# A change to a kernel

A Trainium2 kernel in raw Bass. Each change is traced through the code before it is run; then its result is given, and at the end why.

## The inputs

From the reference program:

~~~python
kernel_name = 'mk_prb_d1_jaxref_r4_eb16c9'
_drawn_inputs = setup_inputs
def setup_inputs(seed: int=0):
    np.random.seed(seed)
    _w = jnp.asarray
    def _L0_attn_setup():
        import jax, jax.numpy as jnp
        import numpy as np
        D_MODEL = 256
        STATE_DIM = 64
        BATCH = 4
        SEQ_LEN = 1024
        key = jax.random.key(seed)
        k_u, k_B, k_C = jax.random.split(key, 3)
        u = jax.random.normal(k_u, (BATCH, SEQ_LEN, D_MODEL), dtype=jnp.float32)
        log_lambda = jnp.linspace(2.94, 4.6, STATE_DIM, dtype=jnp.float32)
        B_w = jax.random.normal(k_B, (STATE_DIM, D_MODEL), dtype=jnp.float32) / np.sqrt(D_MODEL)
        C_w = jax.random.normal(k_C, (D_MODEL, STATE_DIM), dtype=jnp.float32) / np.sqrt(STATE_DIM)
        D = jnp.ones((D_MODEL,), dtype=jnp.float32)
        return {'u': u, 'log_lambda': log_lambda, 'B_w': B_w, 'C_w': C_w, 'D': D}
    _L0_attn_in = _L0_attn_setup()
    def _L0_ffn_setup():
        import jax, jax.numpy as jnp
        import numpy as np
        B, S, D, E, F = (4, 512, 256, 8, 1024)
        MIN_CAPACITY = 4
        def _make_waff():
            g = D // E
            scale = E / D
            w = np.zeros((E, D), np.float32)
            for i in range(E):
                w[i, i * g:(i + 1) * g] = scale
            return jnp.asarray(w)
        key = jax.random.key(seed)
        ks = jax.random.split(key, 6)
        inputs = jax.random.normal(ks[0], (B, S, D), dtype=jnp.float32)
        W1 = jax.random.normal(ks[1], (E, D, F), dtype=jnp.float32) * (1.0 / np.sqrt(D))
        b1 = jnp.zeros((E, F), dtype=jnp.float32)
        W2 = jax.random.normal(ks[2], (E, F, D), dtype=jnp.float32) * (1.0 / np.sqrt(F))
        b2 = jnp.zeros((E, D), dtype=jnp.float32)
        return {'inputs': inputs, 'waff': _make_waff(), 'W1': W1, 'b1': b1, 'W2': W2, 'b2': b2, 'affinity_threshold': jnp.float32(0.5)}
    _L0_ffn_in = _L0_ffn_setup()
    _d = {'L0_attn_u': _L0_attn_in['u'], 'L0_attn_log_lambda': _L0_attn_in['log_lambda'], 'L0_attn_B_w': _L0_attn_in['B_w'], 'L0_attn_C_w': _L0_attn_in['C_w'], 'L0_attn_D': _L0_attn_in['D'], 'L0_ffn_waff': _L0_ffn_in['waff'], 'L0_ffn_W1': _L0_ffn_in['W1'], 'L0_ffn_b1': _L0_ffn_in['b1'], 'L0_ffn_W2': _L0_ffn_in['W2'], 'L0_ffn_b2': _L0_ffn_in['b2'], 'L0_ffn_affinity_threshold': _L0_ffn_in['affinity_threshold']}
    _x0 = _d['L0_attn_u']
    _d['L0_attn_u'] = jax.random.normal(jax.random.fold_in(jax.random.key(seed), 1), (16, 512, 256), dtype=_x0.dtype)
    del _x0
    return _d
def setup_inputs(seed=0):
    import zlib
    import numpy as np
    out = dict(_drawn_inputs(seed))
    spreads = {'L0_attn_D': (1.0, 0.2), 'L0_ffn_b1': (0.0, 0.302), 'L0_ffn_b2': (0.0, 0.1)}
    factors = {}
    for name, (base, spread) in spreads.items():
        noise = np.random.default_rng([zlib.crc32(name.encode()), seed]).standard_normal(out[name].shape)
        drawn = base * np.exp(spread * noise) if base else spread * noise
        out[name] = jnp.asarray(drawn.astype(out[name].dtype))
    for name, factor in factors.items():
        out[name] = (out[name] * factor).astype(out[name].dtype)
    return out
~~~

## The kernel

This version passes the check below. Parts that the changes do not touch are left out, as marked.

~~~python
import concourse.bass as bass
from concourse import mybir
from contextlib import ExitStack
F32 = mybir.dt.float32
F16 = mybir.dt.float16
I32 = mybir.dt.int32
ACT = mybir.ActivationFunctionType
ALU = mybir.AluOpType
AX = mybir.AxisListType
RMAX = bass.bass_isa.ReduceOp.max
P = 128
def moe_ssm_kernel(nc, u, log_lambda, B_w, C_w, D_w, waff, W1, b1, W2, b2, threshold, out, xn_dram, base_dram, num_dram):
    B, S, D = u.shape
    N = B_w.shape[0]
    E, _, F = W1.shape
    Q = S // P
    T = B * Q
    TOKENS = B * S
    K = D // P
    C = F // P
    W = 2 * P
    NT = TOKENS // W + E - 1
    NS = 2 * NT
    PAIRS = B // 2
    UW = K * F
    assert N == 64 and B * E == P and K * F == C * D
    EPS = 1e-5
    XS = 2.0 ** 11
    NEAR = -(2.0 ** -25)
# ... lines 30 to 36 left out
    with ExitStack() as ctx:
        def sb(name, cols, dt=F32, rows=P):
            return ctx.enter_context(nc.sbuf_tensor(name, [rows, cols], dt))
        def sem(name):
            return ctx.enter_context(nc.semaphore(name))
        def part_(t, off, n):
            return t[:, off:off + n]
# ... lines 44 to 47 left out
        ident = sb("ident", P)
        ones = sb("ones", P)
        iota_f = sb("iota_f", P)
        pcol = sb("pcol", 2)
        NE = N + E
        bwt = sb("bwt", K * NE)
        bwk = bwt[:, :].rearrange("p (k n) -> p k n", k=K)
        ct = sb("ct", D)
        d_bc = sb("d_bc", D)
        c_bc = sb("c_bc", D)
# ... lines 58 to 61 left out
        newt = sb("newt", 2 * Q)
        stats = sb("stats", 2 * Q * 6)
        exp_w = sb("exp_w", 2 * E, I32)
        exp_h = sb("exp_h", E, I32)
        tmp_i = sb("tmp_i", 2 * E, I32)
        wnorm = sb("wnorm", E)
        thr_bc = sb("thr_bc", 1)
        mv_s = sb("mv_s", 2 * 4 * Q)
        rstd_s = sb("rstd_s", 2 * 2 * Q)
        ve_s = sb("ve_s", 2 * 2 * Q)
        ratio_all = sb("ratio_all", T)
        wsum = sb("wsum", 4)
        wmax = sb("wmax", 4)
        scale_w = sb("scale_w", 2 * E)
        inv_in = sb("inv_in", E)
        h_scale = sb("h_scale", E)
        inv_out = sb("inv_out", E)
        idx_x = sb("idx_x", 8, I32)
        idx_b = sb("idx_b", 8, I32)
        bits = sb("bits", 8, I32)
        search = sb("search", 8)
        cnt = sb("cnt", 8)
        mv = [part_(mv_s, n * 4 * Q, 4 * Q) for n in range(2)]
        rstd = [part_(rstd_s, n * 2 * Q, 2 * Q) for n in range(2)]
        ve = [part_(ve_s, n * 2 * Q, 2 * Q) for n in range(2)]
        def part(t, off, n):
            return t[:, off:off + n]
        QD = Q * D
        xb = [part(work, n * QD, QD).rearrange("p (q d) -> p q d", q=Q) for n in range(4)]
        xnb = [part(work, (4 + n) * QD, QD).rearrange("p (q d) -> p q d", q=Q) for n in range(2)]
        xnt = [part(work, (6 + n) * QD, QD).rearrange("p (k s) -> p k s", k=K) for n in range(2)]
        hs = [part(work, 8 * QD + n * S, S) for n in range(2)]
        dxn = part(work, 9 * QD, QD).rearrange("p (q d) -> p q d", q=Q)
        iota_i = part(work, 9 * QD + 3 * D, P).bitcast(I32)
        num_rows = part(work, 6 * QD, S)
        idx_all = part(work, 9 * QD + P, NS).bitcast(I32)
        mask_slot = part(work, 9 * QD + P + NS, NS)
        tile_expert = part(work, 9 * QD + P + 2 * NS, NT).bitcast(I32)
# ... lines 100 to 110 left out
        TE = T * E
# ... lines 112 to 128 left out
        HW = C * W
# ... lines 130 to 138 left out
        def g_bank(e):
            return (ps_g[:, 0:2 * D], ps_y[:, 0:2 * D], ps_y[:, 2 * D:4 * D], ps_num[:, 0:2 * D])[e // 2][:, e % 2 * D:(e % 2 + 1) * D]
        def psum(name, cols):
            return ctx.enter_context(nc.psum_tensor(name, [P, cols], F32))
        ps_t = psum("ps_t", 1024)
        ps_bu = psum("ps_bu", 512)
        ps_num = psum("ps_num", 512)
        ps_y = psum("ps_y", 1024)
        ps_s = psum("ps_s", 512)
        ps_g = psum("ps_g", 512)
        bu_bank = [ps_bu, ps_num]
        def y_bank(h, q):
            if h == 0:
                return ps_y[:, q * D:(q + 1) * D]
            return (ps_s, ps_g)[q // 2][:, q % 2 * D:(q % 2 + 1) * D]
        ps_h = [ps_t[:, 0:512], ps_t[:, 512:1024], ps_y[:, 0:512], ps_y[:, 512:1024]]
        CQ = C // 4
        QW = CQ * W
        ps_x = [ps_s, ps_g]
        ps_o = [ps_bu, ps_num]
        s = {n: sem(n) for n in (
            "params_in", "consts", "pe_const", "dve_const", "act_const",
            "x_in0", "x_in1", "x_in2", "x_in3", "w_in0", "w_in1", "w_in2", "w_in3",
            "stats", "std", "rstd_ok", "xn_ok", "xt_ok", "xt_out", "num_ok", "bu_ok", "scan_ok", "y_ok",
            "dx_ok", "base_ok", "xn_out0", "xn_out1", "base_out0", "base_out1", "base_out2", "base_out3",
            "wsum_ok", "wmax_ok", "wscale_ok", "whi_ok", "wlo_ok",
            "dve_chain", "r_pool", "b1_max", "b1_bound", "xnorm_ok", "xroot_ok", "gelu_ok", "gb_ok",
            "g_pe", "g_out", "aff_used", "aff_ok", "aff_t", "oh_ok", "tri_ok", "counts_ok", "z_ok", "exp_ok", "search",
            "key_hi_ok", "hi_found", "key_lo_ok", "lo_found", "e_ok", "tile_no_ok", "planes_ok", "inverse_ok", "idx_ok",
            "kept_ok", "kept_t", "mtok_ok", "kept_e_ok", "kept_inv", "mask_ok",
            "gx0", "gx1", "gb0", "gb1", "sc0", "sc1", "ix", "ib",
            "f_xt", "f_xhi", "f_xlo", "f_h", "f_gelu", "f_hhi", "f_hlo", "f_y", "f_yr", "f_ym", "f_o",
            "gates", "num_out0", "num_out1", "num_back", "num_t", "cleared", "r_dve2", "newton", "wchain", "ratio_c", "ratios_ok")}
        block = ctx.enter_context(nc.Block())
        x_in = [s[f"x_in{n}"] for n in range(4)]
        w_in = [s[f"w_in{n}"] for n in range(4)]
        xn_out = [s[f"xn_out{n}"] for n in range(2)]
        base_out = [s[f"base_out{n}"] for n in range(4)]
        def wait(eng, sm, v):
            if not (isinstance(v, int) and v <= 0):
                eng.wait_ge(sm, v)
        PARAMS = 10 * 16
        PEEL = 4
        assert NT % 2 == 1
        @block.sync
        def _(sp):
            def load(dst, src):
                sp.dma_start(dst, src).then_inc(s["params_in"], 16)
# ... lines 187 to 198 left out
            def number(v, top):
                return v if isinstance(v, int) else sp.snap(v, min_val=0, max_val=top)
            def rows_out(bat, n):
                b = number(bat, B - 1)
                done = bat + 1 if isinstance(bat, int) else sp.snap(bat + 1)
                sp.wait_ge(s["xn_ok"], done)
                sp.dma_start(xn_q[bass.ds(b, 1)].rearrange("a p q d -> (a p) q d"), xnb[n % 2]).then_inc(xn_out[n % 2], 16)
            def base_rows_out(bat, n):
                b = number(bat, B - 1)
                done = bat + 1 if isinstance(bat, int) else sp.snap(bat + 1)
                sp.wait_ge(s["base_ok"], done)
                sp.dma_start(base_q[bass.ds(b, 1)].rearrange("a p q d -> (a p) q d"), xb[n]).then_inc(base_out[n], 16)
            def rows_in(bat, n, left):
                b = number(bat, B - 1)
                left = left if isinstance(left, int) else sp.snap(left)
                sp.wait_ge(base_out[n], left)
                sp.dma_start(xb[n], u_q[bass.ds(b, 1)].rearrange("a p q d -> (a p) q d")).then_inc(x_in[n], 16)
            def num_out(bat, h):
                b = number(bat, B - 1)
                done = bat + 1 if isinstance(bat, int) else sp.snap(bat + 1)
                sp.wait_ge(s["num_ok"], done)
                sp.dma_start(num_q[bass.ds(b, 1)].rearrange("a e s -> (a e) s"), hs[h][N:NE, :]).then_inc(s[f"num_out{h}"], 16)
            def weights_in(e, w, cut_before):
                e_, n = number(e, E - 1), cut_before[1]
                done = cut_before[0] if isinstance(cut_before[0], int) else sp.snap(cut_before[0])
                sp.wait_ge(s["wlo_ok"], done)
                src = (w1_v if w == 0 else w2_v)[bass.ds(e_, 1)].rearrange("a p k f -> (a p) k f")
                sp.dma_start(raw[n].rearrange("p (k f) -> p k f", k=K if w == 0 else C), src).then_inc(w_in[n], 16)
            def turn(i, last=False):
                for pr in range(2):
                    for h in range(2):
                        rows_out(i * 4 + (2 * pr + h), 2 * pr + h)
                    if not last:
                        for w in range(2):
                            weights_in(i * 2 + (pr + 2), w, (i * 4 + (2 * pr + w + 1), 2 * pr + w))
                    for h in range(2):
                        num_out(i * 4 + (2 * pr + h), h)
                    if last and pr == 1:
                        for h in range(2):
                            sp.wait_ge(s[f"num_out{h}"], 16 * (B // 2))
                        sp.wait_ge(s["bu_ok"], B)
                        sp.dma_start(num_rows, num_dram).then_inc(s["num_back"], 16)
                    for h in range(2):
                        base_rows_out(i * 4 + (2 * pr + h), 2 * pr + h)
                    if not last:
                        for h in range(2):
                            rows_in(i * 4 + (2 * pr + 4 + h), 2 * pr + h, i * 16 + 16)
            turn(0)
            with sp.Fori(1, PAIRS // 2 - 1) as i:
                turn(i)
            turn(PAIRS // 2 - 1, last=True)
        @block.gpsimd
        def _(pool):
            g = nc.gpsimd
            link_n = [0]
            def link(ins):
                link_n[0] += 1
                ins.then_inc(s["r_pool"], 1)
                pool.wait_ge(s["r_pool"], link_n[0])
            link(g.memset(ident[:], 1.0))
            link(g.affine_select(out=ident[:], in_=ident[:], compare_op=ALU.is_equal, fill=0.0, base=0,
                                 pattern=[[-1, P]], channel_multiplier=1))
            link(g.memset(ones[:], 1.0))
            link(g.iota(iota_i[:], [[1, P]], base=0, channel_multiplier=0))
            link(g.tensor_copy(iota_f[:], iota_i[:]))
            link(g.iota(iota_i[:, 0:1], [[0, 1]], base=1, channel_multiplier=1))
            g.tensor_copy(pcol[:, 0:1], iota_i[:, 0:1]).then_inc(s["consts"], 1)
            pool.wait_ge(s["consts"], 1)
            def gate(before):
                wait(pool, s["gates"], before)
                g.tensor_tensor(cnt[:, 5:6], ones[:, 0:1], ones[:, 0:1], ALU.add).then_inc(s["gates"], 1)
            def weight_bound(uu, n):
                pool.wait_ge(s["wsum_ok"], uu + 1)
                gate(uu)
                g.partition_all_reduce(wmax[:, n:n + 1], wsum[:, n:n + 1], P, RMAX).then_inc(s["wmax_ok"], 1)
            def turn(i, last=False):
                for pr in range(2):
                    for h in range(2):
                        n = 2 * pr + h
                        bat = i * 4 + n
                        pool.wait_ge(s["xn_ok"], bat + 1)
                        wait(pool, s["dx_ok"], bat * 2)
                        g.tensor_tensor(dxn, xnb[h], d_bc[:].rearrange("p (a d) -> p a d", a=1).to_broadcast([P, Q, D]),
                                        ALU.mult).then_inc(s["dx_ok"], 1)
                        pool.wait_ge(s["dx_ok"], i * 8 + (2 * n + 1))
                        g.tensor_tensor(xb[n], xb[n], dxn, ALU.add).then_inc(s["dx_ok"], 1)
                    if not (last and pr == 1):
                        for w in range(2):
                            weight_bound(i * 4 + (2 * pr + 2 + w), 2 - 2 * pr + w)
            pool.wait_ge(s["params_in"], PARAMS)
            pool.wait_ge(s["pe_const"], 4)
            pool.wait_ge(s["b1_max"], 1)
            g.partition_all_reduce(small[:, 56:64], small[:, 48:56], P, RMAX).then_inc(s["b1_bound"], 1)
            for w in range(2):
                weight_bound(w, w)
            turn(0)
            with pool.Fori(1, PAIRS // 2 - 1) as i:
                turn(i)
            turn(PAIRS // 2 - 1, last=True)
            gx, gb, sc = [s["gx0"], s["gx1"]], [s["gb0"], s["gb1"]], [s["sc0"], s["sc1"]]
            for n in range(2):
                pool.wait_ge(xn_out[n], 16 * (B // 2))
            for n in range(4):
                pool.wait_ge(base_out[n], 16 * (B // 4))
            link(g.tensor_copy(ones16, ones[:]))
            link(g.iota(iota_i[:, 0:T], [[1, Q], [Q, B]], base=0, channel_multiplier=0))
            link(g.tensor_copy(tnum, iota_i[:, 0:T]))
            link(g.tensor_scalar(neg16, ones[:], -1.0, None, ALU.mult))
            g.affine_select(out=tri16, in_=neg16, compare_op=ALU.is_ge, fill=0.0, base=0,
                            pattern=[[-1, P]], channel_multiplier=1).then_inc(s["tri_ok"], 1)
            for quarter in range(4):
                pool.wait_ge(s["e_ok"], 1 + quarter // 2)
                ts = slice(quarter * T // 4, (quarter + 1) * T // 4)
                g.tensor_tensor(v16[:, 1, ts, :], e16[:, ts, :],
                                tnum[:, ts].rearrange("p (t a) -> p t a", a=1).to_broadcast([P, T // 4, NS]),
                                ALU.mult).then_inc(s["tile_no_ok"], 1)
            pool.wait_ge(s["inverse_ok"], 1)
            for p in range(2):
                g.memset(xg[p], 0.0).then_inc(s["cleared"], 1)
            pool.wait_ge(s["cleared"], 2)
            pool.wait_ge(s["idx_ok"], 1)
            bound = pool.to_reg(TOKENS - 1)
            def is_tile(j):
                return not isinstance(j, int) or 0 <= j < NT
            def step(m, r, gate_no):
                t_out, t_base = m - 5, m - 3
                if is_tile(m):
                    wait(pool, s["f_xt"], m - 1)
                    gate(gate_no)
                    g.tensor_copy(idx_x[:, 2 * r:2 * r + 2], idx_all[:, bass.ds(m * 2, 2)]).then_inc(s["ix"], 1)
                    pool.wait_ge(s["ix"], m + 1)
                    gate(gate_no + 1)
                    gate_no = gate_no + 2
                    for h in range(2):
                        g.indirect_dma_start(out=xg[r % 2][:, h * D:(h + 1) * D], out_offset=None, in_=xn_dram,
                                             in_offset=bass.IndirectOffsetOnAxis(
                                                 ap=idx_x[:, 2 * r + h:2 * r + h + 1], axis=0),
                                             bounds_check=bound, oob_is_err=False).then_inc(gx[r % 2], 16)
                rb = (r + 1) % 4
                if is_tile(t_out):
                    pool.wait_ge(s["f_o"], t_out + 1)
                    gate(gate_no)
                    gate_no = gate_no + 1
                if isinstance(m, int) and m == 3:
                    pool.wait_ge(s["mtok_ok"], 1)
                    g.tensor_tensor(e16, e16, mtok.rearrange("p (t a) -> p t a", a=1).to_broadcast([P, T, NS]),
                                    ALU.mult).then_inc(s["kept_e_ok"], 1)
                    pool.wait_ge(s["mask_ok"], 1)
                    for p in range(2):
                        g.memset(bg[p], 0.0).then_inc(s["cleared"], 1)
                    pool.wait_ge(s["cleared"], 4)
                if is_tile(t_base):
                    g.tensor_copy(idx_b[:, 2 * rb:2 * rb + 2], idx_all[:, bass.ds(t_base * 2, 2)]).then_inc(s["ib"], 1)
                if is_tile(t_out):
                    ro = (r + 3) % 4
                    for h in range(2):
                        g.indirect_dma_start(out=out_rows,
                                             out_offset=bass.IndirectOffsetOnAxis(
                                                 ap=idx_b[:, 2 * ro + h:2 * ro + h + 1], axis=0),
                                             in_=og[ro % 2][:, h * D:(h + 1) * D], in_offset=None,
                                             bounds_check=bound, oob_is_err=False).then_inc(sc[ro % 2], 16)
                if is_tile(t_base):
                    pool.wait_ge(s["ib"], t_base + 1)
                    gate(gate_no)
                    gate_no = gate_no + 1
                    for h in range(2):
                        g.indirect_dma_start(out=bg[rb % 2][:, h * D:(h + 1) * D], out_offset=None, in_=base_dram,
                                             in_offset=bass.IndirectOffsetOnAxis(
                                                 ap=idx_b[:, 2 * rb + h:2 * rb + h + 1], axis=0),
                                             bounds_check=bound, oob_is_err=False).then_inc(gb[rb % 2], 16)
                return gate_no
            gates = B
            for m in range(8):
                gates = step(m, m % 4, gates)
            with pool.Fori(2, NT // 4) as i:
                for r in range(4):
                    step(i * 4 + r, r, i * 16 + (gates - 32 + 4 * r))
            gates += 4 * (NT // 4 * 4 - 8)
            for m in range(NT // 4 * 4, NT + 5):
                gates = step(m, m % 4, gates)
            for p in range(2):
                pool.wait_ge(sc[p], 32 * ((NT + 1 - p) // 2))
        @block.scalar
        def _(act):
            a = nc.scalar
            def wload(e, w, slot):
                v = (w1_v if w == 0 else w2_v)[bass.ds(e, 1)].rearrange("a p k f -> (a p) k f")
                dst = raw[slot].rearrange("p (k f) -> p k f", k=K if w == 0 else C)
                act.dma_start(dst, v).then_inc(w_in[slot], 16)
# ... lines 388 to 395 left out
            def deviation(pair, pr):
                act.wait_ge(s["stats"], pair + 1)
                a.activation(rstd[pr], ve[pr], ACT.Sqrt).then_inc(s["std"], 1)
            def high_parts(pair, pr):
                act.wait_ge(s["wscale_ok"], pair + 1)
                for w in range(2):
                    uu = pair * 2 + w
                    a.activation(whi[:, bass.ds(uu * UW, UW)], raw[2 * pr + w], ACT.Copy,
                                 scale=scale_w[:, bass.ds(uu, 1)]).then_inc(s["whi_ok"], 1)
            def weight_sums(pair, pr, loads):
                for w in range(2):
                    n = 2 * pr + w
                    act.wait_ge(w_in[n], loads)
                    a.activation(whi[:, bass.ds((pair * 2 + w) * UW, UW)], raw[n], ACT.Abs,
                                 accum_out=wsum[:, n:n + 1]).then_inc(s["wsum_ok"], 1)
            def turn(i, first=False, last=False):
                for pr in range(2):
                    pair = i * 2 + pr
                    if not (first and pr == 0):
                        high_parts(pair, pr)
                    for h in range(2):
                        for k in range(K):
                            m = (2 * pr + h) * K + k
                            act.wait_ge(s["xt_ok"], i * (4 * K) + (m + 1))
                            if not (first and pr == 0):
                                act.wait_ge(s["bu_ok"], i * 4 + (2 * pr + h - 1))
                            a.copy(xnt[h][:, k, :], ps_t[:, k * S:(k + 1) * S]).then_inc(s["xt_out"], 1)
                    if first and pr == 0:
                        high_parts(pair, pr)
                    if not (last and pr == 1):
                        weight_sums(pair + 1, 1 - pr, i * 16 + 16 * (1 + pr))
                    if last and pr == 1:
                        act.wait_ge(s["xnorm_ok"], 1)
                        a.activation(sq0, xnorm, ACT.Sqrt).then_inc(s["xroot_ok"], 1)
                    for h in range(2):
                        act.wait_ge(s["bu_ok"], i * 4 + (2 * pr + h + 1))
                        if not (first and pr == 0):
                            act.wait_ge(s[f"num_out{h}"], i * 32 + 16 * pr)
                        a.copy(hs[h][N:NE, :], bu_bank[h][N:NE, :]).then_inc(s["num_ok"], 1)
                    if not (last and pr == 1):
                        deviation(pair + 1, 1 - pr)
# ... lines 437 to 447 left out
            def then(ins):
                chain[0] += 1
                ins.then_inc(s["search"], 1)
                act.wait_ge(s["search"], chain[0])
# ... lines 452 to 463 left out
            def split_x(j, p):
                act.wait_ge(s["f_xt"], j + 1)
                if not (isinstance(j, int) and j < 2):
                    act.wait_ge(s["f_h"], (j - 1) * 4)
                a.activation(xhi[p].rearrange("p k t -> p (k t)"), ps_x[p][:, 0:K * W], ACT.Copy,
                             scale=XS).then_inc(s["f_xhi"], 1)
# ... lines 470 to 480 left out
            def step(j, p):
                split_x(j + 1, 1 - p)
                hidden(j)
            split_x(0, 0)
            for j in range(PEEL):
                step(j, j % 2)
            with act.Fori(PEEL // 2, NT // 2) as i:
                for p in range(2):
                    step(i * 2 + p, p)
            hidden(NT - 1)
        @block.tensor
        def _(pe):
# ... lines 493 to 495 left out
            for k in range(K):
                t.transpose(ps_s[:, k * N:(k + 1) * N], st_b[:, k * P:(k + 1) * P], ident[0:N, 0:N])
            last = t.transpose(ps_s[:, 128 + 0:128 + P], st_c[:, 0, :, :].rearrange("p r n -> p (r n)"), ident[:])
            last = t.transpose(ps_s[:, 128 + P:128 + 2 * P], st_c[:, 1, :, :].rearrange("p r n -> p (r n)"), ident[:])
            last.then_inc(s["pe_const"], 1)
            for k in range(K):
                last = t.transpose(ps_s[:, 384 + k * E:384 + (k + 1) * E], st_w[:, k * P:(k + 1) * P], ident[0:E, 0:E])
            last.then_inc(s["pe_const"], 1)
            t.transpose(ps_g[:, 64:64 + E * C], st_b1, ident[0:E * C, 0:E * C]).then_inc(s["pe_const"], 1)
            t.matmul(ps_g[:, 128:128 + D], ones[0:E, :], st_b2, start=True, stop=True).then_inc(s["pe_const"], 1)
            pe.wait_ge(s["dve_const"], 1)
            for k in range(K):
                last = t.matmul(ps_g[:, 0:E], ones[:], watsq[:, k * E:(k + 1) * E], start=(k == 0), stop=(k == K - 1))
            last.then_inc(s["pe_const"], 1)
            def turn(i):
                for pr in range(2):
                    pair = i * 2 + pr
                    for h in range(2):
                        bat = i * 4 + (2 * pr + h)
                        pe.wait_ge(s["xn_ok"], bat + 1)
                        for k in range(K):
                            if not (isinstance(i, int) and i == 0 and pr == 0 and h == 0):
                                pe.wait_ge(s["xt_out"], bat * K + (k + 1 - K))
                            for q in range(Q):
                                last = t.transpose(ps_t[:, k * S + q * P:k * S + (q + 1) * P],
                                                   xnb[h][:, q, k * P:(k + 1) * P], ident[:])
                            last.then_inc(s["xt_ok"], 1)
                    for h in range(2):
                        bat = i * 4 + (2 * pr + h)
                        pe.wait_ge(s["xt_out"], bat * K + K)
                        if not (isinstance(i, int) and i == 0 and pr == 0):
                            pe.wait_ge(s["scan_ok"], bat - 1)
                            pe.wait_ge(s["num_ok"], bat - 1)
                        for k in range(K):
                            last = t.matmul(bu_bank[h][0:NE, :], bwk[:, k, :], xnt[h][:, k, :],
                                            start=(k == 0), stop=(k == K - 1))
                        last.then_inc(s["bu_ok"], 1)
                    for h in range(2):
                        bat = i * 4 + (2 * pr + h)
                        if not (isinstance(i, int) and i == 0 and pr == 0):
                            pe.wait_ge(s["base_ok"], bat - 1)
                        pe.wait_ge(s["scan_ok"], bat + 1)
                        for q in range(Q):
                            last = t.matmul(y_bank(h, q), hs[h][0:N, q * P:(q + 1) * P], ct[0:N, :],
                                            start=True, stop=True)
                        last.then_inc(s["y_ok"], 1)
            pe.wait_ge(s["dve_const"], 2)
            turn(0)
            with pe.Fori(1, PAIRS // 2) as i:
                turn(i)
            pe.wait_ge(s["num_back"], 16)
            pe.wait_ge(s["scan_ok"], B)
            pe.wait_ge(s["num_ok"], B)
            for q in range(Q):
                last = t.transpose(ps_num[:, q * P:(q + 1) * P], num_rows[:, q * P:(q + 1) * P], ident[:])
            last.then_inc(s["num_t"], 1)
            def masked(e):
                for c in range(C):
                    n = e * C + c
                    w2h = whi[:, (2 * e + 1) * UW + c * D:(2 * e + 1) * UW + (c + 1) * D]
                    w2l = wlo[:, (2 * e + 1) * UW + c * D:(2 * e + 1) * UW + (c + 1) * D]
                    gh = gb16[:, n:n + 1].to_broadcast([P, P])
                    gl = gb16[:, E * C + n:E * C + n + 1].to_broadcast([P, P])
                    t.matmul(g_bank(e), gh, w2h, start=(c == 0), stop=False)
                    t.matmul(g_bank(e), gh, w2l, start=False, stop=False)
                    last = t.matmul(g_bank(e), gl, w2h, start=False, stop=(c == C - 1))
                last.then_inc(s["g_pe"], 1)
            pe.wait_ge(s["aff_ok"], 1)
            for q in range(Q):
                t.transpose(ps_t[:, q * P:(q + 1) * P], aff[:, q * P:(q + 1) * P], ident[:])
            t.matmul(ps_t[:, S:S + 1], ones[:], small[:, 16:17], start=True, stop=True).then_inc(s["aff_t"], 1)
            pe.wait_ge(s["gb_ok"], 1)
            pe.wait_ge(s["base_ok"], B)
# ... lines 569 to 571 left out
            t.matmul(ps_s[:, 0:TE], tri16, oh16, start=True, stop=True)
            t.matmul(ps_bu[:, 0:TE], ones16, oh16, start=True, stop=True).then_inc(s["counts_ok"], 1)
            for e in range(1, E):
                masked(e)
# ... lines 576 to 581 left out
            def kept_tokens():
                pe.wait_ge(s["kept_ok"], 1)
                for q in range(Q):
                    last = t.transpose(ps_num[:, q * P:(q + 1) * P], eq_rows[:, q * P:(q + 1) * P], ident[:])
                last.then_inc(s["kept_t"], 1)
# ... lines 587 to 638 left out
            def step(j, p, k):
                rows_t(j + 1, 1 - p, k + p)
                up(j, p)
                if isinstance(j, int) and j == 0:
                    kept_tokens()
                else:
                    down(j - 1, 1 - p)
                if isinstance(j, int) and j == 1:
                    kept_slots()
# ... lines 648 to 657 left out
        def _(dve):
            v = nc.vector
            link_n = [0]
            def link(ins):
                link_n[0] += 1
                ins.then_inc(s["dve_chain"], 1)
                dve.wait_ge(s["dve_chain"], link_n[0])
            def power_of_two(dst, src, n, exps):
                link(v.tensor_scalar(exps, src.bitcast(I32), 23, None, ALU.logical_shift_right))
                link(v.tensor_scalar(exps, exps, -1.0, 268.0, ALU.mult, ALU.add))
                link(v.tensor_scalar(exps, exps, 250.0, 4.0, ALU.min, ALU.max))
                link(v.tensor_scalar(dst.bitcast(I32), exps, 23, None, ALU.logical_shift_left))
            def stats_of(pair, nb, first, between=lambda h: None):
                pr = nb // 2
                for h in range(2):
                    n = nb + h
                    if isinstance(pair, int):
                        dve.wait_ge(x_in[n], 16 * (pair // 2 + 1))
                    else:
                        dve.wait_ge(x_in[n], first)
                    for q in range(Q):
                        c = (h * Q + q) * 6
                        last = v.bn_stats(stats[:, c:c + 6], xb[n][:, q, :])
                    if h == 1:
                        last.then_inc(s["r_dve2"], 1)
                    between(h)
                dve.wait_ge(s["r_dve2"], pair * 2 + 1)
                v.memset(cnt[:, 4:5], 0.0)
                for c in range(2 * Q):
                    last = v.bn_aggr(mv[pr][:, 2 * c:2 * c + 2], stats[:, c * 6:(c + 1) * 6])
                last.then_inc(s["r_dve2"], 1)
                dve.wait_ge(s["r_dve2"], pair * 2 + 2)
                v.tensor_scalar(ve[pr], mv[pr].rearrange("p (t m) -> p t m", m=2)[:, :, 1],
                                EPS, None, ALU.add).then_inc(s["stats"], 1)
            def rstd_of(pair, pr, between=lambda n: None):
                r_ = rstd[pr]
                v_ = ve[pr]
                nw = s["newton"]
                dve.wait_ge(s["std"], pair + 1)
                v.reciprocal(r_, r_).then_inc(nw, 1)
                between(0)
                dve.wait_ge(nw, pair * 5 + 1)
                v.tensor_tensor(newt[:, :], r_, r_, ALU.mult).then_inc(nw, 1)
                between(1)
                dve.wait_ge(nw, pair * 5 + 2)
                v.tensor_tensor(newt[:, :], newt[:, :], v_, ALU.mult).then_inc(nw, 1)
                between(2)
                dve.wait_ge(nw, pair * 5 + 3)
                v.tensor_scalar(newt[:, :], newt[:, :], -0.5, 1.5, ALU.mult, ALU.add).then_inc(nw, 1)
                between(3)
                dve.wait_ge(nw, pair * 5 + 4)
                v.tensor_tensor(r_, r_, newt[:, :], ALU.mult).then_inc(nw, 1)
                dve.wait_ge(nw, pair * 5 + 5)
                v.tensor_tensor(newt[:, :], mv[pr].rearrange("p (t m) -> p t m", m=2)[:, :, 1], r_,
                                ALU.mult).then_inc(s["ratio_c"], 1)
                dve.wait_ge(s["ratio_c"], pair + 1)
                v.tensor_tensor(ratio_all[:, bass.ds(pair * (2 * Q), 2 * Q)], newt[:, :], r_,
                                ALU.mult).then_inc(s["ratios_ok"], 1)
            def weight_scales(pair, pr, steps=False):
                ws = s["wchain"]
                ex = exp_w[:, bass.ds(pair * 2, 2)]
                def step(n):
                    if n == 0:
                        dve.wait_ge(s["wmax_ok"], pair * 2 + 2)
                        v.tensor_scalar(ex, wmax[:, 2 * pr:2 * pr + 2].bitcast(I32), 23, None,
                                        ALU.logical_shift_right).then_inc(ws, 1)
                        return
                    dve.wait_ge(ws, pair * 3 + n)
                    if n == 1:
                        v.tensor_scalar(ex, ex, -1.0, 268.0, ALU.mult, ALU.add).then_inc(ws, 1)
                    elif n == 2:
                        v.tensor_scalar(ex, ex, 250.0, 4.0, ALU.min, ALU.max).then_inc(ws, 1)
                    else:
                        v.tensor_scalar(scale_w[:, bass.ds(pair * 2, 2)].bitcast(I32), ex, 23, None,
                                        ALU.logical_shift_left).then_inc(s["wscale_ok"], 1)
                if steps:
                    return step
                for n in range(4):
                    step(n)
            def low_part(pair, pr, w):
                uu = pair * 2 + w
                dve.wait_ge(s["whi_ok"], uu + 1)
                v.scalar_tensor_tensor(out=wlo[:, bass.ds(uu * UW, UW)], in0=raw[2 * pr + w],
                                       scalar=scale_w[:, bass.ds(uu, 1)], in1=whi[:, bass.ds(uu * UW, UW)],
                                       op0=ALU.mult, op1=ALU.subtract).then_inc(s["wlo_ok"], 1)
            def add_y(bat, n):
                dve.wait_ge(s["y_ok"], bat + 1)
                dve.wait_ge(s["dx_ok"], bat * 2 + 2)
                xf = xb[n].rearrange("p q d -> p (q d)")
                if n % 2 == 0:
                    v.tensor_tensor(xf, ps_y[:, :], xf, ALU.add).then_inc(s["base_ok"], 1)
                else:
                    v.tensor_tensor(xf[:, 0:2 * D], ps_s[:, 0:2 * D], xf[:, 0:2 * D], ALU.add)
                    v.tensor_tensor(xf[:, 2 * D:4 * D], ps_g[:, 0:2 * D], xf[:, 2 * D:4 * D],
                                    ALU.add).then_inc(s["base_ok"], 1)
            def te(x):
                return x.rearrange("p (t e) -> p t e", e=E)
            def bt_(x):
                return x.rearrange("p (t a) -> p t a", a=1).to_broadcast([P, T, E])
            def be_(x):
                return x.rearrange("p (a e) -> p a e", a=1).to_broadcast([P, T, E])
            def square_norms():
                dve.wait_ge(s["ratios_ok"], PAIRS)
                v.tensor_copy(xnorm.rearrange("p (q b) -> p q b", q=Q),
                              ratio_all[:, :].rearrange("p (b q) -> p q b", q=Q)).then_inc(s["xnorm_ok"], 1)
            def norms():
                dve.wait_ge(s["xroot_ok"], 1)
                link(v.tensor_scalar(sq1, sq0, 1e-30, None, ALU.max))
                link(v.reciprocal(ratio, sq1))
                link(v.tensor_tensor(sq1, ratio, xnorm, ALU.mult))
                link(v.tensor_tensor(ratio, sq1, sq0, ALU.add))
                link(v.tensor_scalar(xnorm, ratio, 0.5 * float(D) ** 0.5, None, ALU.mult))
            def denominators():
                link(v.tensor_tensor(te(den), bt_(xnorm), be_(wnorm[:, :]), ALU.mult))
                link(v.tensor_scalar(den, den, 1e-9, None, ALU.add))
            def turn(i, first=False, last=False):
                for pr in range(2):
                    pair = i * 2 + pr
                    if last and pr == 1:
                        square_norms()
                    for h in range(2):
                        n = 2 * pr + h
                        bat = i * 4 + n
                        if not (first and pr == 0):
                            dve.wait_ge(s["xt_ok"], (bat - 1) * K)
                            dve.wait_ge(s["dx_ok"], (bat - 2) * 2 + 1)
                            dve.wait_ge(xn_out[h], pair * 16)
                        for q in range(Q):
                            tt = h * Q + q
                            ins = v.tensor_scalar(xnb[h][:, q, :], xb[n][:, q, :], mv[pr][:, 2 * tt:2 * tt + 1],
                                                  rstd[pr][:, tt:tt + 1], ALU.subtract, ALU.mult)
                        ins.then_inc(s["xn_ok"], 1)
                    if not (first and pr == 0):
                        low_part(pair, pr, 0)
                        low_part(pair, pr, 1)
                    def states(h):
                        dve.wait_ge(s["bu_ok"], i * 4 + (2 * pr + h + 1))
                        v.tensor_tensor_scan(hs[h][0:N, :], lam_c[0:N, :].to_broadcast([N, S]), bu_bank[h][0:N, :], 0.0,
                                             ALU.mult, ALU.add).then_inc(s["scan_ok"], 1)
                    if first and pr == 0:
                        weight_scales(0, 0)
                    if last and pr == 1:
                        norms()
                        states(0)
                        denominators()
                        states(1)
                        link(v.reciprocal(rden, den))
                    else:
                        stats_of(pair + 1, 2 * (1 - pr), i * 16 + 16 * (1 + pr), states)
                    if first and pr == 0:
                        low_part(0, 0, 0)
                        low_part(0, 0, 1)
                    for h in range(2):
                        add_y(i * 4 + (2 * pr + h), 2 * pr + h)
                    if not (last and pr == 1):
                        rstd_of(pair + 1, 1 - pr, weight_scales(pair + 1, 1 - pr, steps=True))
            stats_of(0, 0, None)
            dve.wait_ge(s["pe_const"], 2)
            v.tensor_copy(bwk[:, :, 0:N], ps_s[:, 0:K * N].rearrange("p (k n) -> p k n", k=K))
            v.tensor_copy(ct[:, :], ps_s[:, 128:128 + D])
            link(v.tensor_copy(bwk[:, :, N:NE], ps_s[:, 384:384 + K * E].rearrange("p (k n) -> p k n", k=K)))
            v.tensor_tensor(watsq.rearrange("p (k n) -> p k n", k=K), bwk[:, :, N:NE], bwk[:, :, N:NE], ALU.mult).then_inc(s["dve_const"], 1)
            dve.wait_ge(s["pe_const"], 5)
            dve.wait_ge(s["act_const"], 1)
            link(v.tensor_scalar(lam[:, 2:3], lam[:, 1:2], 1.0, None, ALU.add))
            link(v.reciprocal(lam[:, 3:4], lam[:, 2:3]))
            dve.wait_ge(s["act_const"], 2)
            v.tensor_copy(b1t[:, :], ps_g[:, 64:64 + E * C])
            v.tensor_copy(c_bc[:, :], ps_g[:, 128:128 + D])
            link(v.tensor_scalar(small[:, 8:16], small[:, 0:8], 1e-30, None, ALU.max))
            link(v.reciprocal(small[:, 24:32], small[:, 8:16]))
            link(v.tensor_tensor(small[:, 32:40], small[:, 24:32], ps_g[:, 0:E], ALU.mult))
# ... lines 830 to 832 left out
            dve.wait_ge(s["dve_const"], 2)
            v.tensor_reduce(small[:, 48:56], b1t[:, :].rearrange("p (e c) -> p e c", c=C), AX.X, ALU.max,
                            apply_absolute_value=True).then_inc(s["b1_max"], 1)
            rstd_of(0, 0)
            turn(0, first=True)
# ... lines 838 to 843 left out
            link(v.tensor_tensor(aff, ps_num[:, 0:TE], rden, ALU.mult))
            v.tensor_reduce(small[:, 16:17], aff, AX.X, ALU.add).then_inc(s["aff_ok"], 1)
            dve.wait_ge(s["aff_t"], 1)
            z, cap = small[:, 19:20], small[:, 21:22]
# ... lines 848 to 931 left out
            def half_tile(half):
                ts = slice(half * T // 2, (half + 1) * T // 2)
                v.tensor_tensor(e16[:, ts, :], iota_f[:, 0:NS].rearrange("p (a j) -> p a j", a=1).to_broadcast([P, T // 2, NS]),
                                hi_f[:, ts].rearrange("p (t a) -> p t a", a=1).to_broadcast([P, T // 2, NS]),
                                ALU.is_equal).then_inc(s["e_ok"], 1)
            def place(quarter):
                ts = slice(quarter * T // 4, (quarter + 1) * T // 4)
                v.tensor_tensor(lo16[:, ts, :], iota_f[:, :].rearrange("p (a l) -> p a l", a=1).to_broadcast([P, T // 4, P]),
                                lo_f[:, ts].rearrange("p (t a) -> p t a", a=1).to_broadcast([P, T // 4, P]),
                                ALU.is_equal).then_inc(s["planes_ok"], 1)
# ... lines 942 to 988 left out
            def kept_half_tiles():
                dve.wait_ge(s["kept_t"], 1)
                link(v.tensor_tensor(aff, ps_num[:, 0:S], oh16, ALU.mult))
                v.tensor_reduce(mtok, te(aff), AX.X, ALU.add).then_inc(s["mtok_ok"], 1)
            def kept_by_slot():
                dve.wait_ge(s["kept_inv"], 1)
                v.tensor_copy(mask_slot, ps_num[:, 0:NS]).then_inc(s["mask_ok"], 1)
            def masked_sum():
                for e in range(E):
                    link(v.tensor_tensor(c_bc[:, :], c_bc[:, :], g_bc[:, e * D:(e + 1) * D], ALU.add))
            gb = [s["gb0"], s["gb1"]]
            sc = [s["sc0"], s["sc1"]]
            def x_low(j, p):
                dve.wait_ge(s["f_xhi"], j + 1)
                v.scalar_tensor_tensor(out=xlo[p].rearrange("p k t -> p (k t)"), in0=ps_x[p][:, 0:K * W], scalar=XS,
                                       in1=xhi[p].rearrange("p k t -> p (k t)"), op0=ALU.mult,
                                       op1=ALU.subtract).then_inc(s["f_xlo"], 1)
# ... lines 1006 to 1038 left out
            def step(j, p, k):
                x_low(j + 1, 1 - p)
                if isinstance(j, int) and j == 0:
                    kept_half_tiles()
                if isinstance(j, int) and j == 1:
                    kept_by_slot()
                h_parts(j, p)
                if isinstance(j, int) and j == 1:
                    masked_sum()
                if not (isinstance(j, int) and j < 1):
                    result(j - 1, 1 - p, k - 1 + p)
# ... lines 1050 to 1059 left out
_INS = ["L0_attn_u", "L0_attn_log_lambda", "L0_attn_B_w", "L0_attn_C_w", "L0_attn_D", "L0_ffn_waff",
        "L0_ffn_W1", "L0_ffn_b1", "L0_ffn_W2", "L0_ffn_b2", "L0_ffn_affinity_threshold"]
def kernel(**inputs):
# ... lines 1063 to 1067 left out
    for name in _INS:
# ... lines 1069 to 1072 left out
        args.append(nc.dram_tensor(name, a.shape, F32, kind="ExternalInput").ap())
    shape = inputs["L0_attn_u"].shape
    out = nc.dram_tensor("out", shape, F32, kind="ExternalOutput").ap()
    rows = [shape[0] * shape[1], shape[2]]
    xn = nc.dram_tensor("xn_rows", rows, F32).ap()
    base = nc.dram_tensor("base_rows", rows, F32).ap()
    num = nc.dram_tensor("router_rows", [shape[0] * inputs["L0_ffn_waff"].shape[0], shape[1]], F32).ap()
# ... lines 1080 to 1083 left out
~~~

## The check

Each version is built for the chip and then run in the instruction-level simulator with its race detector on. The run must end, and the outputs must be finite and agree with the reference within bounds. A version can fail by a data race, a semaphore race, a deadlock, NaN or inf, wrong values, a read of memory that it has not written, or a refusal by the build. The simulator fills memory that was never written with NaN and refuses most reads of bytes that still belong to an earlier tile. The race detector takes semaphore waits and drains, with what follows from them, as order. Queue order serves between TensorE's matmuls and transposes, except in the row-tile case below; on another engine it does not order a compute instruction's write after an earlier compute instruction's read, whatever the distance. It also counts as data races, when nothing orders them, two engines on one PSUM bank and 32-partition quadrant, reads included; two matmuls from different row tiles of one tiling mode into one bank and quadrant; and two Pool instructions in which different Q7 cores both read or both write the same 16 partitions, the cores being counted from each operand's start partition. A wait on an engine's compute instruction covers its earlier compute instructions. Most reads of SBUF or PSUM bytes last written under another tensor's name are refused, padding included.

## Change 1, to the kernel above

~~~diff
--- before.py
+++ after.py
@@ -71,7 +71,9 @@
         ve_s = sb("ve_s", 2 * 2 * Q)
         ratio_all = sb("ratio_all", T)
         wsum = sb("wsum", 4)
-        wmax = sb("wmax", 4)
+        wmax = sb("wmax", 2)
+        wdiag = sb("wdiag", 4)
+        wtop = sb("wtop", 4)
         scale_w = sb("scale_w", 2 * E)
         inv_in = sb("inv_in", E)
         h_scale = sb("h_scale", E)
@@ -161,7 +163,7 @@
             "x_in0", "x_in1", "x_in2", "x_in3", "w_in0", "w_in1", "w_in2", "w_in3",
             "stats", "std", "rstd_ok", "xn_ok", "xt_ok", "xt_out", "num_ok", "bu_ok", "scan_ok", "y_ok",
             "dx_ok", "base_ok", "xn_out0", "xn_out1", "base_out0", "base_out1", "base_out2", "base_out3",
-            "wsum_ok", "wmax_ok", "wscale_ok", "whi_ok", "wlo_ok",
+            "wsum_ok", "wsum_t", "wtop_ok", "wdiag_ok", "wmax_ok", "wcopy_ok", "wscale_ok", "whi_ok", "wlo_ok",
             "dve_chain", "r_pool", "b1_max", "b1_bound", "xnorm_ok", "xroot_ok", "gelu_ok", "gb_ok",
             "g_pe", "g_out", "aff_used", "aff_ok", "aff_t", "oh_ok", "tri_ok", "counts_ok", "z_ok", "exp_ok", "search",
             "key_hi_ok", "hi_found", "key_lo_ok", "lo_found", "e_ok", "tile_no_ok", "planes_ok", "inverse_ok", "idx_ok",
@@ -267,10 +269,6 @@
             def gate(before):
                 wait(pool, s["gates"], before)
                 g.tensor_tensor(cnt[:, 5:6], ones[:, 0:1], ones[:, 0:1], ALU.add).then_inc(s["gates"], 1)
-            def weight_bound(uu, n):
-                pool.wait_ge(s["wsum_ok"], uu + 1)
-                gate(uu)
-                g.partition_all_reduce(wmax[:, n:n + 1], wsum[:, n:n + 1], P, RMAX).then_inc(s["wmax_ok"], 1)
             def turn(i, last=False):
                 for pr in range(2):
                     for h in range(2):
@@ -282,15 +280,10 @@
                                         ALU.mult).then_inc(s["dx_ok"], 1)
                         pool.wait_ge(s["dx_ok"], i * 8 + (2 * n + 1))
                         g.tensor_tensor(xb[n], xb[n], dxn, ALU.add).then_inc(s["dx_ok"], 1)
-                    if not (last and pr == 1):
-                        for w in range(2):
-                            weight_bound(i * 4 + (2 * pr + 2 + w), 2 - 2 * pr + w)
             pool.wait_ge(s["params_in"], PARAMS)
             pool.wait_ge(s["pe_const"], 4)
             pool.wait_ge(s["b1_max"], 1)
             g.partition_all_reduce(small[:, 56:64], small[:, 48:56], P, RMAX).then_inc(s["b1_bound"], 1)
-            for w in range(2):
-                weight_bound(w, w)
             turn(0)
             with pool.Fori(1, PAIRS // 2 - 1) as i:
                 turn(i)
@@ -367,7 +360,7 @@
                                                  ap=idx_b[:, 2 * rb + h:2 * rb + h + 1], axis=0),
                                              bounds_check=bound, oob_is_err=False).then_inc(gb[rb % 2], 16)
                 return gate_no
-            gates = B
+            gates = 0
             for m in range(8):
                 gates = step(m, m % 4, gates)
             with pool.Fori(2, NT // 4) as i:
@@ -507,7 +500,13 @@
             for k in range(K):
                 last = t.matmul(ps_g[:, 0:E], ones[:], watsq[:, k * E:(k + 1) * E], start=(k == 0), stop=(k == K - 1))
             last.then_inc(s["pe_const"], 1)
-            def turn(i):
+            def weight_bound(pair, pr, bank):
+                pe.wait_ge(s["wsum_ok"], pair * 2 + 2)
+                t.transpose(bank[0:2, 0:P], wsum[:, 2 * pr:2 * pr + 2], ident[:]).then_inc(s["wsum_t"], 1)
+                pe.wait_ge(s["wdiag_ok"], pair + 1)
+                t.matmul(bank[:, S:S + 2], ones[0:2, :], wdiag[0:2, 2 * pr:2 * pr + 2],
+                         start=True, stop=True).then_inc(s["wmax_ok"], 1)
+            def turn(i, last=False):
                 for pr in range(2):
                     pair = i * 2 + pr
                     for h in range(2):
@@ -517,9 +516,9 @@
                             if not (isinstance(i, int) and i == 0 and pr == 0 and h == 0):
                                 pe.wait_ge(s["xt_out"], bat * K + (k + 1 - K))
                             for q in range(Q):
-                                last = t.transpose(ps_t[:, k * S + q * P:k * S + (q + 1) * P],
+                                done = t.transpose(ps_t[:, k * S + q * P:k * S + (q + 1) * P],
                                                    xnb[h][:, q, k * P:(k + 1) * P], ident[:])
-                            last.then_inc(s["xt_ok"], 1)
+                            done.then_inc(s["xt_ok"], 1)
                     for h in range(2):
                         bat = i * 4 + (2 * pr + h)
                         pe.wait_ge(s["xt_out"], bat * K + K)
@@ -527,22 +526,27 @@
                             pe.wait_ge(s["scan_ok"], bat - 1)
                             pe.wait_ge(s["num_ok"], bat - 1)
                         for k in range(K):
-                            last = t.matmul(bu_bank[h][0:NE, :], bwk[:, k, :], xnt[h][:, k, :],
+                            done = t.matmul(bu_bank[h][0:NE, :], bwk[:, k, :], xnt[h][:, k, :],
                                             start=(k == 0), stop=(k == K - 1))
-                        last.then_inc(s["bu_ok"], 1)
+                        done.then_inc(s["bu_ok"], 1)
                     for h in range(2):
                         bat = i * 4 + (2 * pr + h)
                         if not (isinstance(i, int) and i == 0 and pr == 0):
                             pe.wait_ge(s["base_ok"], bat - 1)
                         pe.wait_ge(s["scan_ok"], bat + 1)
                         for q in range(Q):
-                            last = t.matmul(y_bank(h, q), hs[h][0:N, q * P:(q + 1) * P], ct[0:N, :],
-                                            start=True, stop=True)
-                        last.then_inc(s["y_ok"], 1)
+                            done = t.matmul(y_bank(h, q), hs[h][0:N, q * P:(q + 1) * P], ct[0:N, :],
+                                               start=True, stop=True)
+                        done.then_inc(s["y_ok"], 1)
+                    if not (last and pr == 1):
+                        pe.wait_ge(s["xt_out"], (i * 4 + 2 * pr + 2) * K)
+                        weight_bound(pair + 1, 1 - pr, ps_t)
             pe.wait_ge(s["dve_const"], 2)
+            weight_bound(0, 0, ps_y)
             turn(0)
-            with pe.Fori(1, PAIRS // 2) as i:
+            with pe.Fori(1, PAIRS // 2 - 1) as i:
                 turn(i)
+            turn(PAIRS // 2 - 1, last=True)
             pe.wait_ge(s["num_back"], 16)
             pe.wait_ge(s["scan_ok"], B)
             pe.wait_ge(s["num_ok"], B)
@@ -713,13 +717,20 @@
                 dve.wait_ge(s["ratio_c"], pair + 1)
                 v.tensor_tensor(ratio_all[:, bass.ds(pair * (2 * Q), 2 * Q)], newt[:, :], r_,
                                 ALU.mult).then_inc(s["ratios_ok"], 1)
-            def weight_scales(pair, pr, steps=False):
+            def weight_scales(pair, pr, bank, steps=False):
                 ws = s["wchain"]
                 ex = exp_w[:, bass.ds(pair * 2, 2)]
                 def step(n):
                     if n == 0:
-                        dve.wait_ge(s["wmax_ok"], pair * 2 + 2)
-                        v.tensor_scalar(ex, wmax[:, 2 * pr:2 * pr + 2].bitcast(I32), 23, None,
+                        dve.wait_ge(s["wsum_t"], pair + 1)
+                        v.tensor_reduce(wmax[0:2, pr:pr + 1], bank[0:2, 0:P], AX.X, ALU.max).then_inc(s["wtop_ok"], 1)
+                        dve.wait_ge(s["wtop_ok"], pair + 1)
+                        v.tensor_scalar(wdiag[0:2, 2 * pr:2 * pr + 2], ident[0:2, 0:2], wmax[0:2, pr:pr + 1], None,
+                                        ALU.mult).then_inc(s["wdiag_ok"], 1)
+                        dve.wait_ge(s["wmax_ok"], pair + 1)
+                        v.tensor_copy(wtop[:, 2 * pr:2 * pr + 2], bank[:, S:S + 2]).then_inc(s["wcopy_ok"], 1)
+                        dve.wait_ge(s["wcopy_ok"], pair + 1)
+                        v.tensor_scalar(ex, wtop[:, 2 * pr:2 * pr + 2].bitcast(I32), 23, None,
                                         ALU.logical_shift_right).then_inc(ws, 1)
                         return
                     dve.wait_ge(ws, pair * 3 + n)
@@ -795,7 +806,7 @@
                         v.tensor_tensor_scan(hs[h][0:N, :], lam_c[0:N, :].to_broadcast([N, S]), bu_bank[h][0:N, :], 0.0,
                                              ALU.mult, ALU.add).then_inc(s["scan_ok"], 1)
                     if first and pr == 0:
-                        weight_scales(0, 0)
+                        weight_scales(0, 0, ps_y)
                     if last and pr == 1:
                         norms()
                         states(0)
@@ -810,7 +821,7 @@
                     for h in range(2):
                         add_y(i * 4 + (2 * pr + h), 2 * pr + h)
                     if not (last and pr == 1):
-                        rstd_of(pair + 1, 1 - pr, weight_scales(pair + 1, 1 - pr, steps=True))
+                        rstd_of(pair + 1, 1 - pr, weight_scales(pair + 1, 1 - pr, ps_t, steps=True))
             stats_of(0, 0, None)
             dve.wait_ge(s["pe_const"], 2)
             v.tensor_copy(bwk[:, :, 0:N], ps_s[:, 0:K * N].rearrange("p (k n) -> p k n", k=K))
~~~

### Trace

1. Hunks in order.
 - SBUF: `wmax` 4 columns become 2; new `wdiag` and `wtop`, 4 columns each.
 - Semaphores: new `wsum_t`, `wtop_ok`, `wdiag_ok`, `wcopy_ok`.
 - Pool: `weight_bound` (wait `wsum_ok`, `gate(uu)`, all-reduce into `wmax`) is removed with both call sites.
 - Pool: `gates = B` becomes `gates = 0`.
 - PE: new `weight_bound(pair, pr, bank)`, a transpose into `bank[0:2, 0:P]` and a matmul into `bank[:, S:S+2]`.
 - PE: `turn` gains `last`; the local `last` becomes `done`. A `weight_bound` on `ps_t` ends each pair, one on `ps_y` precedes `turn(0)`, and the loop is `Fori(1, 3)` plus a final turn.
 - DVE: `weight_scales` takes a bank; step 0 becomes reduce, diagonal, copy, exponent shift. Two call sites pass `ps_y` and `ps_t`.

2. Numbers: B=16, S=512, D=256, E=8, Q=4, K=2, PAIRS=8, PAIRS//2=4, NT=39. `ps_t` and `ps_y` are 1024 fp32 columns, two 2 KiB banks each, so `bank[0:2, 0:128]` is in the first bank and `bank[:, 512:514]` in the second. `ps_y` is created with 1024 columns, so column 514 is inside it. The declared SBUF columns grow by 24 bytes a partition; the total cannot be formed because allocations are left out. The semaphore list comes to about 104 names, below the 256 on the core, of which some are reserved.

3. Is the arithmetic the old one? The transpose takes `wsum[:, 2pr:2pr+2]`, [128,2], against `ident[:]` [128,128] and gives [2,128]: row w holds weight w's partition sums. The reduce gives `wmax[w, pr]`. `wdiag` is the 2x2 identity times that per-partition scalar. With `ones[0:2, :]` as lhsT, out[m, n] = sum over k of wdiag[k, n] = the maximum of weight n, on all 128 partitions. The sums are of absolute values, so positive, and only the exponent is used. This equals the old all-reduce.

4. Operand legality. The matmul has K=2, M=128, N=2, fp32, both operands starting at partition 0; `ones[0:E, :]` with K=8 has the same form. The fp32 transpose writes fp32 into PSUM. The reduce and the copy each take one PSUM input. The diagonal has `ident` and a [2,1] scalar, both SBUF and both at partition 0, so no quadrant mismatch. `wtop` is bitcast from SBUF. All are permitted for their engines.

5. First reads. `wmax[0:2, pr]` is written by the reduce before its read, with `wtop_ok` waited. `wdiag[0:2, 2pr:2pr+2]` is written whole before PE's wait on `wdiag_ok`. `wtop` is copied on 128 partitions, all of which the M=128 matmul wrote. `ident` on DVE is a new read: DVE has waited for `pe_const` 5, whose PE transposes consume `ident`. PE's own first wait is in left-out lines 493 to 495, but those transposes needed it already.

6. Semaphore counts. `wsum_ok` gives 2 per pair; PE waits `pair * 2 + 2`: 2 for pair 0, 16 for pair 7. The other new ones and `wmax_ok` give 1 per pair and are waited at `pair + 1`: 1 up to 8. PE calls `weight_bound` once before the turns, then with pair+1 = 1..7, skipped at `last and pr == 1`. DVE calls `weight_scales(0, 0, ps_y)` and then pair+1 = 1..7 under the same condition. In turn 1 (i=1, pr=0) PE uses pair 3, slot 1; DVE uses pair 3, `1 - pr` = 1. `wchain` still rises by 3 per pair. Each semaphore has one incrementing engine.

7. Does start-up deadlock? PE stops at `weight_bound(0, 0, ps_y)` until `wsum_ok` 2, then `wdiag_ok` 1, before any x transpose. ACT's first `weight_sums` is in left-out lines; the removed Pool code waited for the same counts, and no printed line inside ACT's `turn` yields pair 0, so it comes before `turn(0)`. DVE reaches `weight_scales(0, 0, ps_y)` after `rstd_of(0, 0)` and the two normalisations, which the `first and pr == 0` branch frees from `xt_ok`. DVE needs `std` from ACT, not PE's turn. The handshake finishes and PE enters `turn(0)`.

8. Could a later pair close a cycle? At the end of pair 0, PE waits for `xt_out` (0+0+2)*2 = 4, then `wsum_ok` 4, then `wdiag_ok` 2. ACT does four `xnt` copies, `high_parts(0)` (its `wscale_ok` 1 came in step 7), then `weight_sums(1)`, which waits for DMA loads only. DVE does the scans, `low_part`, `add_y` (`y_ok` precedes PE's new wait), then `std` 2 from `deviation(1)`. ACT's next `high_parts(1)` waits for `wscale_ok` 2, but the Abs pass for pair 1 and `deviation(1)` are before it. For pair 2, the Abs pass needs `w_in` 32, whose load needs `wlo_ok` 1 and 2, made by `low_part(0, ...)` earlier. No wait points forward.

9. PSUM reuse on `ps_t`. Before the transpose, `xt_out` at `(i * 4 + 2 * pr + 2) * K` covers every ACT copy of this pair: 4, then 8, then 12. Between transpose and matmul PE waits for `wdiag_ok`, so the reduce is over. Can the next pair's transposes overwrite column 512 while DVE copies it? The old `xt_out` guard is already met, so it does not help. PE also waits for `xn_ok` at `bat + 1`; DVE issues that normalisation after all of `rstd_of`, whose `between(0)` held the copy and a wait on `wcopy_ok`. That orders it in both banks.

10. PSUM reuse on `ps_y`. The first y matmuls wait for `scan_ok` 1; DVE's scan follows `weight_scales(0, 0, ps_y)` with its waits, so both reads are done. In between PE writes `ps_t`, `ps_bu` and `ps_num` only. The K=2 matmul and its neighbours all start at row 0, and the DVE handshake orders any reuse of the bank.

11. SBUF rewrites. `wsum` slot 0 is rewritten by `weight_sums(2)`; ACT has passed `high_parts(0)`, whose `wscale_ok` follows DVE's wait on `wsum_t` 1. `wdiag` slot 0 is rewritten for pair 2 after DVE waited for `wmax_ok` 1, the matmul that read it; the same wait covers the earlier read of `wmax`. `wtop` is reread only through `wchain`. These are ordered.

12. Removed waits. Pool loses `wsum_ok`; its turn touches `xnb`, `dxn` and `xb`, guarded by `xn_ok` and `dx_ok`. After the turns Pool waits for all `xn_out` and `base_out`; the last `base_ok` follows `low_part(7)` and so ACT's last weight passes. DVE loses its order after Pool via `wmax_ok`; its rewrites of `xnb` and `xb` wait for `dx_ok` themselves, and such a wait also covers the earlier bias all-reduce.

13. Does `gates = 0` fit? Steps 0 to 7 add 2 each, plus 5 base and 3 out: 24. In the loop at i=2 the value is 32 + (24 − 32 + 4r) = 24 + 4r. The constant −8 is a negative offset on a loop value, like `bat - 1` in PE. At i=8, r=3 the step starts at 132 and ends at 136; `gates += 4 * 28` gives 136. The counts agree.

14. Weighing. No printed line yields a race, a deadlock or a wrong value. Left-out lines bear on ACT's start-up order and the SBUF total. The riskiest new access is DVE's copy from `ps_t[:, 512:514]` against the next pair's transposes, closed by `pe.wait_ge(s["xn_ok"], bat + 1)`. The forecast is a pass.

Verdict before the run: it passes the check (chance of passing: 86 in 100).

### Result

The version passed the check. It also gave the right result on a Trainium2 chip.

## Why change 1 passed

A near version failed with a data race:

~~~text
PsumBankConflict: PSUM bank conflict (core 0): DVE READ(ps_t) and the earlier PE WRITE(ps_t) both use PSUM bank 1, partitions 0-31, and nothing orders them: the earlier instruction is PE instruction #20 and engine DVE is only synchronized with PE instructions through #12.
Prior Instruction I-1937 :  PE Matmult out=[dt.float32@ps_t_set+896:[[1024, 128], [1, 128]]] in=[dt.float32@ident_set:[[128, 128], [1, 128]], dt.float32@work_set+4992:[[10240, 128], [1, 128]]] start_tensor_calc=True stop_tensor_calc=True is_transpose=True tile_size=(128, 128) tile_position=(0, 0)  update:S[xt_ok]++1
[cut]
~~~

From that version to this one (the hunks that bear on the fault; 2 others are left out):

~~~diff
--- before.py
+++ after.py
@@ -501,9 +501,9 @@
                 last = t.matmul(ps_g[:, 0:E], ones[:], watsq[:, k * E:(k + 1) * E], start=(k == 0), stop=(k == K - 1))
             last.then_inc(s["pe_const"], 1)
-            def weight_bound(pair, pr):
+            def weight_bound(pair, pr, bank):
                 pe.wait_ge(s["wsum_ok"], pair * 2 + 2)
-                t.transpose(ps_t[0:2, 0:P], wsum[:, 2 * pr:2 * pr + 2], ident[:]).then_inc(s["wsum_t"], 1)
+                t.transpose(bank[0:2, 0:P], wsum[:, 2 * pr:2 * pr + 2], ident[:]).then_inc(s["wsum_t"], 1)
                 pe.wait_ge(s["wdiag_ok"], pair + 1)
-                t.matmul(ps_t[:, S:S + 2], ones[0:2, :], wdiag[0:2, 2 * pr:2 * pr + 2],
+                t.matmul(bank[:, S:S + 2], ones[0:2, :], wdiag[0:2, 2 * pr:2 * pr + 2],
                          start=True, stop=True).then_inc(s["wmax_ok"], 1)
             def turn(i, last=False):
@@ -541,7 +541,7 @@
                     if not (last and pr == 1):
                         pe.wait_ge(s["xt_out"], (i * 4 + 2 * pr + 2) * K)
-                        weight_bound(pair + 1, 1 - pr)
+                        weight_bound(pair + 1, 1 - pr, ps_t)
             pe.wait_ge(s["dve_const"], 2)
-            weight_bound(0, 0)
+            weight_bound(0, 0, ps_y)
             turn(0)
             with pe.Fori(1, PAIRS // 2 - 1) as i:
@@ -724,10 +724,10 @@
                     if n == 0:
                         dve.wait_ge(s["wsum_t"], pair + 1)
-                        v.tensor_reduce(wmax[0:2, pr:pr + 1], ps_t[0:2, 0:P], AX.X, ALU.max).then_inc(s["wtop_ok"], 1)
+                        v.tensor_reduce(wmax[0:2, pr:pr + 1], bank[0:2, 0:P], AX.X, ALU.max).then_inc(s["wtop_ok"], 1)
                         dve.wait_ge(s["wtop_ok"], pair + 1)
                         v.tensor_scalar(wdiag[0:2, 2 * pr:2 * pr + 2], ident[0:2, 0:2], wmax[0:2, pr:pr + 1], None,
                                         ALU.mult).then_inc(s["wdiag_ok"], 1)
                         dve.wait_ge(s["wmax_ok"], pair + 1)
-                        v.tensor_copy(wtop[:, 2 * pr:2 * pr + 2], ps_t[:, S:S + 2]).then_inc(s["wcopy_ok"], 1)
+                        v.tensor_copy(wtop[:, 2 * pr:2 * pr + 2], bank[:, S:S + 2]).then_inc(s["wcopy_ok"], 1)
                         dve.wait_ge(s["wcopy_ok"], pair + 1)
                         v.tensor_scalar(ex, wtop[:, 2 * pr:2 * pr + 2].bitcast(I32), 23, None,
@@ -807,5 +807,5 @@
                                              ALU.mult, ALU.add).then_inc(s["scan_ok"], 1)
                     if first and pr == 0:
-                        weight_scales(0, 0)
+                        weight_scales(0, 0, ps_y)
                     if last and pr == 1:
                         norms()
~~~

The weakest place is the first pair. The prologue matmul into `bank[:, S:S + 2]` is read by DVE in `weight_scales(0, 0, ps_y)`, which stands after both batch-0 and batch-1 normalisations. `xn_ok` 1 is therefore already out, and PE may start `turn(0)`'s x transposes before the copy to `wtop`; for `i == 0`, `pr == 0`, `h == 0` no `xt_out` wait holds them.

With `bank = ps_t`, as in the near version, those transposes write both `ps_t` banks. The message names the k=1, q=3 transpose (`ps_t_set+896`, `work_set+4992` = `xnb[0]` at 4096+768+128) against a DVE read in bank 1. That read is the copy of columns 512 and 513, since the reduce reads only columns 0 to 127, which lie in the first bank. Batch 0 has eight x transposes, which makes them #13 to #20 and #12 the prologue's `wmax_ok` matmul, the last PE instruction that the copy waits for.

Here `ps_y` is next written by the y matmuls behind `pe.wait_ge(s["scan_ok"], bat + 1)`, and DVE issues that scan after its `wcopy_ok` wait. Later pairs may use `ps_t`: their copy sits in `between(0)`, before the next `xn_ok`.

The deciding rule, two engines on one bank and quadrant need an order, is stated by the Trainium skill's PSUM page and by the message.

The trace in hindsight. Step 10 decided it: it closes `ps_y` with `scan_ok` 1 behind `weight_scales(0, 0, ps_y)`, the very order that the near version lacked on `ps_t`. Step 9 closes the later pairs. Step 14 ranks that later `ps_t` copy as riskiest, while the near run broke at the first pair. Recounted: 24 more bytes of declared columns, 104 semaphores, `xt_out` 4, 8, 12, gates 24 and 136. Step 7 rested on left-out ACT lines for the start-up order, step 5 on left-out PE lines for its first wait, and step 2 left the SBUF total open; the pass settles these for this version.

To carry over. When a cross-engine reduction moves onto TensorE and borrows a PSUM bank, check for the prologue call as well as the loop that the reader's last read comes before the signal that releases the next writer of that bank.
